# A change to a kernel

A Trainium2 kernel in raw Bass. Each change is traced through the code before it is run; then its result is given, and at the end why.

## The inputs

From the reference program:

~~~python
kernel_name = 'mk_perceiver_d1_seqx_r4_b6d09a'
~~~

The reference program's inputs, by name, type and shape:

~~~text
x: float32 [1, 128, 512]
ctx_2048: float32 [1, 12544, 512]
L0_xattn_Wq: float32 [512, 2048]
L0_xattn_Wk: float32 [512, 2048]
L0_xattn_Wv: float32 [512, 2048]
L0_xattn_Wo: float32 [2048, 512]
L0_attn_log_decay: float32 [16]
L0_attn_Wq: float32 [512, 512]
L0_attn_Wk: float32 [512, 512]
L0_attn_Wv: float32 [512, 512]
L0_attn_Wo: float32 [512, 512]
L0_attn_Wg1: float32 [512, 32]
L0_attn_Wg2: float32 [32, 512]
L0_attn_norm_w: float32 [512]
L0_ffn_w1: float32 [2048, 512]
L0_ffn_b1: float32 [2048]
L0_ffn_ln_g: float32 [2048]
L0_ffn_ln_b: float32 [2048]
L0_ffn_w2: float32 [512, 2048]
L0_ffn_b2: float32 [512]
~~~

## The kernel

This version passes the check below. Parts that the changes do not touch are left out, as marked.

~~~python
from contextlib import ExitStack
import concourse.bass as bass
from concourse import mybir
P = 128
D = 512
KC = D // P
H = 16
HD = 128
SKV = 12544
CT = 2
CW = CT * P
NCH = SKV // CW
CHW = KC * CW + CT * D
PW = CHW // H
QW = 4 * PW
F = 2048
AH = 16
AHD = D // AH
WP = 16
EPS = 1e-5
NP = H // 2
WIN = 3
RING = 4
BLK = 2 * P
SLOT = 2 * 7 * BLK
LAG = 2
# ... lines 27 to 32 stand in the diff
ALU = mybir.AluOpType
ACT = mybir.ActivationFunctionType
F32 = mybir.dt.float32
F16 = mybir.dt.float16
BF16 = mybir.dt.bfloat16
AX = mybir.AxisListType
def make_steps():
    steps = []
    for r in range(-1, NCH // WIN + 1):
        for e in range(NP):
            a = r * WIN + e * WIN // NP
            lo, hi = max(a, 0), min(a + WIN, NCH)
            if lo < hi:
                steps.append((e, lo, hi - lo))
    return steps
STEPS = make_steps()
NS = len(STEPS)
def user(c, last):
    of = [k for k, (_, a, w) in enumerate(STEPS) if a <= c < a + w]
    return of[-1] if last else of[0]
def make_splits():
    at = [-1 if c == 0 else user(c, False) - 2 if c < RING else user(c - RING, True) + 1 for c in range(NCH)]
    assert all(b - a >= 2 for a, b in zip(at, at[1:])) and all(user(c, False) - at[c] >= 2 for c in range(1, NCH))
    return at
# ... lines 57 to 70 left out
def perceiver_layer(nc, x_d, ctx_d, qk_d, vo_d, aw_d, wg1_d, wg2_d, w12_d, ld_d, normw_d, b1_d,
                    lng_d, lnb_d, b2_d, ident_d, diff_d, mask_d, out_d):
    es = ExitStack()
    with es:
        def sb(name, cols, dt=F32):
            return es.enter_context(nc.sbuf_tensor(name, [P, cols], dt))
        def pb(name, cols):
            return es.enter_context(nc.psum_tensor(name, [P, cols], F32))
# ... lines 79 to 84 stand in the diff
        nring = sb("nring", TRW)
        acc = sb("acc", H * D)
        stage = sb("stage", 8 * BLK)
        prob = sb("prob", 8 * WIN * P)
        pp = sb("pp", 2 * 7 * WIN * P, F16)
        pt = sb("pt", 2 * 2 * 7 * WIN * P, F16)
        part_e = sb("part_e", WIN * P)
        part_u = sb("part_u", WIN * P)
        part_v = sb("part_v", BLK)
        wst = sb("wst", 2 * D)
# ... lines 95 to 100 stand in the diff
        rsum = sb("rsum", H)
        alpha = sb("alpha", H)
        mx = sb("mx", 4)
        rl = sb("rl", 2)
        wabs = sb("wabs", 2 * WP)
        wsc = sb("wsc", 8)
        st = sb("st", 64)
        mhalf = sb("mhalf", AH)
# ... lines 109 to 115 stand in the diff
        ring_vo = bulk[:, VO:VO + NVO * SL]
        aw_q, lnbb = (pt[:, n * 2 * F:(n + 1) * 2 * F].bitcast(F32) for n in range(2))
        b2b, nwb = wst[:, 0:D], wst[:, D:2 * D]
        aw_k, aw_v, aw_o = (nring[:, n * KC * D:(n + 1) * KC * D] for n in range(3))
        xin, x1 = (nring[:, 3 * KC * D + n * D:3 * KC * D + (n + 1) * D] for n in range(2))
# ... lines 121 to 126 left out
        x2 = prob[:, 5 * D:6 * D]
        xt, qt = acc[:, 8 * D:9 * D], acc[:, 9 * D:9 * D + 2 * HD]
        def acc_of(h):
            at = (h + 4) % H * D
            return acc[:, at:at + D]
        def qk_place(i):
            return (i, 1) if i < 10 else ((0, 1, 2, 8, 9, 0)[i - 10], 2 + (i == 15))
        def qk_slot(i):
            n = qk_place(i)[0]
            if n >= 4:
                at = ring_slot((n - 2) // 2) * SLOT // 2
                return (bulk, nring)[n % 2][:, at:at + 2 * D]
            return (acc[:, 0:2 * D], wst[:, :], acc[:, 6 * D:8 * D], acc[:, 14 * D:16 * D])[n]
# ... lines 140 to 150 left out
        GROUP = 4
# ... lines 152 to 156 left out
        def t_moving(k, run, lo, blk, c):
            first, stride, n = run
            at = first * SLOT + ((lo * 7 + blk) * 2 + c) * P
# ... lines 160 to 162 left out
        def t_part(c, lo):
            at = ring_slot(c) * SLOT + lo * 7 * BLK
# ... lines 165 to 167 left out
        def q_part(e, lo, blk=0, n=1):
            at = 2 * TRW + ((e * 2 + lo) * 7 + blk) * BLK
            return bulk16[:, at:at + n * BLK]
        def n_part(c, lo, blk):
            at = ring_slot(c) * SLOT + (lo * 7 + blk) * BLK
            return nring16[:, at:at + BLK]
        ps_s = pb("ps_s", 1024)
        ps_t = pb("ps_t", 1024)
        ps_v = pb("ps_v", 1024)
        ps_w = pb("ps_w", 1024)
        ps_u, ps_a = ps_v[:, 0:D], ps_v[:, D:2 * D]
# ... lines 179 to 181 left out
        def h_turned(n):
            return (ps_t, ps_s)[n // 2][:, (n % 2) * D:(n % 2) * D + D // 2].bitcast(BF16)
        def h_bank(n):
            return (ps_s, ps_t)[n // 2][:, (n % 2) * D:(n % 2 + 1) * D]
# ... lines 186 to 189 left out
        def bank_a(k):
            return ps_s[:, D:D + cols(k)]
        def bank_e(k):
            return ps_s[:, D - cols(k):D]
        def bank_b(k):
            return ps_t[:, D - cols(k):D]
        def bank_d(k):
            return ps_t[:, D:D + cols(k)]
        def row_of(g):
            return (ps_w, ps_v)[g][:, D - BLK:D + BLK]
        def heads_of(k):
            return 2 * STEPS[k][0], 2 * STEPS[k][0] + 1
        def visit(k):
            return sum(e == STEPS[k][0] for e, _, _ in STEPS[:k])
# ... lines 204 to 214 stand in the diff
        in_vo = [sem(f"in_vo{k}") for k in range(NVO)]
        in_ctx = sem("in_ctx")
        in_nt = [sem(f"in_nt{g}") for g in range(2)]
# ... lines 218 to 223 stand in the diff
        in_bc = sem("in_bc")
        half_set = sem("half_set")
        dve = sem("dve")
        lnx = sem("lnx")
# ... lines 228 to 270 left out
        lo_done = sem("lo_done")
# ... lines 272 to 287 left out
        w_abs = sem("w_abs")
        w_sum = sem("w_sum")
        w_all = sem("w_all")
        w_step = sem("w_step")
        w_quant = sem("w_quant")
        dec_p = sem("dec_p")
# ... lines 294 to 300 stand in the diff
        o_cp = sem("o_cp")
        out_mm = sem("out_mm")
        x2_done = sem("x2_done")
        p_mm = sem("p_mm")
# ... lines 305 to 336 left out
        def p_at(k, g, lo=0, blk=0):
# ... lines 338 to 340 left out
        def pp_part(k, lo, blk, n=1):
            at = p_at(k, blk // GROUP, lo, blk % GROUP)
# ... lines 343 to 350 left out
        def nmax_of(k, g, before=0):
            at = (visit(k) - before) % 2 * H + heads_of(k)[g]
# ... lines 353 to 355 left out
        def q_piece(i):
            at = 0 if i % 2 else 2 * BLK
# ... lines 358 to 361 left out
        def _(sp):
            def load_qk(g):
                if g >= 10:
                    sp.wait_ge(qk_mm, (1, 2, 3, 9, 10, 11)[g - 10])
                sp.dma_start(qk_slot(g), qk_d[Q_ORDER[g]]).then_inc(in_qk[qk_place(g)[0]], 16)
            def load_ctx(c):
                if c:
                    sp.wait_ge(ctx_lo, 3 * c)
                for n, blk in enumerate((B11, B12, B21, B22)):
                    sp.dma_start(stage[:, blk * BLK:(blk + 1) * BLK].rearrange("p (c n) -> p c n", c=2),
                                 ctx_d[4 * c + n // 2].rearrange("p (c h n) -> p c h n", c=2, h=2)[:, :, n % 2]).then_inc(in_ctx, 16)
            def turn_n(c):
                sp.wait_ge(ctx_lo, 3 * (c + 1))
                if c >= RING:
                    sp.wait_ge(v4_done, user(c - RING, True) + 1)
                sp.dma_start_transpose(whole_slot(nring16, c).rearrange("p (t q) -> p t q", q=P),
                                       whole_slot(bulk16, c)).then_inc(in_nt[c % 2], 16)
            def turn_p(k, g):
                sp.wait_ge(lo_done, 5 * k + (2, 5)[g])
                if k >= LAG:
                    sp.wait_ge(v4_done, k - 1)
                at, n = p_at(k, g), (8, 6)[g] * cols(k)
                to = pt_at(k) + at
                sp.dma_start_transpose(pt[:, to:to + n].rearrange("p (t q) -> p t q", q=P), pp[:, at:at + n]).then_inc(in_pt[g], 16)
            sp.dma_start(xin0, x_d).then_inc(in_x, 16)
            sp.dma_start(ident[:, :], ident_d).then_inc(in_x, 16)
# ... lines 388 to 390 left out
            for g in range(2, 6):
                load_qk(g)
            load_ctx(1)
# ... lines 394 to 411 stand in the diff
            load_qk(12)
            for k in range(1, NS + 1):
                turn_p(k - 1, 0)
                turn_p(k - 1, 1)
                for c in range(1, NCH):
                    if SPLIT_AT[c] == k - 2:
# ... lines 418 to 433 stand in the diff
                    if SPLIT_AT[c] == k + 2:
                        load_ctx(c)
                if k == 3:
                    load_qk(13)
                    load_qk(14)
                elif k == 4:
                    load_qk(15)
            sp.wait_ge(s4_done, NS)
            sp.wait_ge(in_pt[1], 16 * NS)
            sp.dma_start(diff[:, :], diff_d).then_inc(in_const, 16)
            sp.dma_start(mask[:, :], mask_d).then_inc(in_const, 16)
            sp.dma_start(ld[:, :], ld_d.rearrange("(o n) -> o n", o=1).to_broadcast([P, AH])).then_inc(in_const, 16)
            sp.dma_start(wg1[:, :], wg1_d).then_inc(in_const, 16)
            sp.dma_start(wg2[0:AHD, :], wg2_d).then_inc(in_const, 16)
            for f in range(NVO, NVO + 3):
                load_vo(f)
            sp.wait_ge(v4_done, NS)
            sp.dma_start(aw_q, aw_d[0]).then_inc(in_aw, 16)
            for n, w in enumerate((aw_k, aw_v)):
                load_vo(NVO + 3 + n)
                sp.dma_start(w, aw_d[n + 1]).then_inc(in_aw2[n], 16)
            sp.dma_start(xin, x_d).then_inc(in_xr, 16)
            for f in range(NVO + 5, H):
                load_vo(f)
            sp.dma_start(aw_o, aw_d[3]).then_inc(in_aw2[2], 16)
            for n in range(2):
                sp.wait_ge(out_w[n], 16 * WP)
                sp.dma_start(tern[:, n * WP * D:(n + 1) * WP * D].rearrange("p (n d) -> p n d", d=D),
                             tern_d[n * WP:(n + 1) * WP].rearrange("n p d -> p n d")).then_inc(in_tern, 16)
            for dst, src, n in ((nwb, normw_d, D), (b1b, b1_d, F), (lngb, lng_d, F), (lnbb, lnb_d, F), (b2b, b2_d, D)):
                sp.dma_start(dst, src.rearrange("(o n) -> o n", o=1).to_broadcast([P, n])).then_inc(in_bc, 16)
            sp.wait_ge(res, 1)
            sp.dma_start(out_d, slot(15)).then_inc(stored, 16)
            sp.wait_ge(stored, 16)
        @block.gpsimd
        def _(pool):
# ... lines 470 to 475 left out
            def piece(t, n):
                return t[:, n * BLK:(n + 1) * BLK]
            sums_t = [4]
            def sum_t(j, at):
                pool.wait_ge(in_ctx, 64 * (j + 1))
                pool.wait_ge(s2_done, at + 1)
                for dst, a, b in T_SUMS:
                    nc.gpsimd.tensor_tensor(piece(stage, dst), piece(stage, a), piece(stage, b),
                                            ALU.subtract).then_inc(t_sum, 1)
# ... lines 485 to 487 left out
            def sums(k):
# ... lines 489 to 492 left out
                total = lsum[:, h:h + 2]
                for b, op in ((alpha, ALU.mult), (rsum, ALU.add)):
# ... lines 495 to 497 left out
            for k in range(NS):
                found = prep_at(k + 1)
                if k:
# ... lines 501 to 507 stand in the diff
            rsqrt_guess(2, st[:, 9:10], st[:, 8:9], 1)
            rsqrt_guess(3, st[:, 9:10], st[:, 8:9], 1)
            rsqrt_guess(4, st[:, 9:10], st[:, 8:9], 1)
            rsqrt_guess(5, st[:, 13:14], st[:, 12:13], 1)
        @block.scalar
        def _(act):
            act.wait_ge(ytp, 1)
            nc.scalar.activation(xt[:, :], ps_s[:, 0:D], ACT.Copy).then_inc(ytc, 1)
            def q_copy(ii):
# ... lines 517 to 519 left out
                nc.scalar.activation(qt[:, :], ps_c[:, BLK:2 * BLK], ACT.Copy).then_inc(q_cp, 1)
            def q_out(ii):
                q32_free(act, ii)
                for g, (bank, done) in enumerate(((ps_u, q_even), (ps_a, q_odd))):
                    act.wait_ge(qk_mm, 2 * ii + 1 + g)
                    nc.scalar.activation(q_piece(2 * ii + g), bank[:, :], ACT.Copy, scale=Q_SCALE).then_inc(done, 1)
            def q_hi_blocks(ii, at, n, done):
                act.wait_ge(q_even, ii + 1)
                act.wait_ge(q_odd, ii + 1)
                if at + n == 7:
# ... lines 530 to 532 left out
                nc.scalar.activation(q_part(STEPS[ii][0], 0, at, n), q_blocks(ii)[:, at * BLK:(at + n) * BLK], ACT.Copy).then_inc(done, 1)
            def q_hi_part(ii):
                q_hi_blocks(ii, 0, 7, q_hi)
            def split_hi(k):
# ... lines 537 to 540 left out
                if 0 < c < RING:
                    act.wait_ge(qk_mm, (6, 8, H)[c - 1])
                elif c:
                    turned(act, c - RING)
                nc.scalar.activation(t_part(c, 0), stage[:, 0:7 * BLK], ACT.Copy, scale=CTX_SCALE).then_inc(ctx_hi, 1)
            def exp_head(k, g):
                h = heads_of(k)[g]
                act.wait_ge(nm_done[g], k + 1)
                if k:
                    act.wait_ge(lo_done, 5 * k)
# ... lines 551 to 554 left out
                nc.scalar.activation(prob_of(k, g), scores_of(k, g), ACT.Exp, bias=nmax_of(k, g), scale=EXP_SCALE,
                                     accum_out=total).then_inc(exp_done[g], 1)
            def hi_part(k, blk, n, sums):
# ... lines 558 to 563 left out
                nc.scalar.activation(pp_part(k, 0, blk, n), prob_part(k, blk, n), ACT.Copy, scale=P_SCALE).then_inc(hi_done, 1)
            def value_a(k):
# ... lines 566 to 568 left out
                nc.scalar.activation(val_b, val_a, ACT.Copy).then_inc(va_copied, 1)
            def value_e_u(k):
                act.wait_ge(v5_done, k + 1)
                act.wait_ge(d_done, min(k + 1 + LAG, NS))
                nc.scalar.activation(part_e[:, 0:BLK], val_e, ACT.Copy).then_inc(ve_copied, 1)
# ... lines 574 to 576 left out
                nc.scalar.activation(part_v[:, :], val_b, ACT.Copy).then_inc(vu_copied, 1)
            def first_values(k):
                if k >= 4:
                    act.wait_ge(q_lo, 7 if k < 6 else NP)
                for g in (1, 0):
                    act.wait_ge((v4_done, ve_done)[g], k + 1)
                    nc.scalar.activation(acc_of(heads_of(k)[g]), row_of(g), ACT.Copy).then_inc(acc_done[g], 1)
            def score_a(k):
                act.wait_ge(s1_done, k + 1)
                nc.scalar.activation(bank_b(k), bank_a(k), ACT.Copy).then_inc(a_copied, 1)
            def score_e(k):
# ... lines 588 to 590 left out
                nc.scalar.activation(part_e[:, 0:cols(k)], bank_e(k), ACT.Copy).then_inc(e_copied, 1)
            def score_u(k):
                act.wait_ge(s6_done, k + 1)
                nc.scalar.activation(part_u[:, 0:cols(k)], bank_b(k), ACT.Copy).then_inc(u_copied, 1)
# ... lines 595 to 598 left out
            def step(k):
# ... lines 600 to 611 left out
                    q_hi_blocks(1, 3, 4, q_hi)
                elif k + 1 < NP:
                    q_hi_part(k + 1)
                if ii < NP:
# ... lines 616 to 626 stand in the diff
                if k >= LAG:
                    value_a(k - LAG)
                exp_head(k, 1)
                if k >= LAG:
# ... lines 631 to 650 left out
                if visit(k):
                    for g, h in enumerate(heads_of(k)):
                        last = nc.scalar.activation(alpha[:, h:h + 1], nmax_of(k, g, 1), ACT.Exp, bias=nmax_of(k, g), scale=-1.0)
                    last.then_inc(al_done, 1)
# ... lines 655 to 657 left out
            nc.scalar.activation(t_part(0, 0)[:, 0:3 * BLK], stage[:, 0:3 * BLK], ACT.Copy, scale=CTX_SCALE).then_inc(ctx_hi0, 1)
            q_copy(0)
            act.wait_ge(t_sum, 4)
            nc.scalar.activation(t_part(0, 0)[:, 3 * BLK:7 * BLK], stage[:, 3 * BLK:7 * BLK], ACT.Copy,
                                 scale=CTX_SCALE).then_inc(ctx_hi, 1)
            q_out(0)
            q_hi_blocks(0, 0, 3, q_hi0)
# ... lines 665 to 681 stand in the diff
            act.wait_ge(ytp, 2)
            nc.scalar.activation(slot(1), ps_t[:, 0:D], ACT.Copy).then_inc(ytc, 1)
            for n, src in enumerate((ps_s[:, 0:D], ps_s[:, D:2 * D])):
                act.wait_ge(p_mm, n + 1)
                nc.scalar.activation(slot(3 + 2 * n), src, ACT.Silu).then_inc(a_silu, 1)
            act.wait_ge(p_mm, 3)
            nc.scalar.activation(g1t[0:AHD, :], ps_u[0:AHD, 0:P], ACT.Copy).then_inc(g1_cp, 1)
# ... lines 689 to 691 left out
            nc.scalar.activation(slot(12), ps_b[:, :], ACT.Tanh, scale=0.5).then_inc(a_exp, 1)
            nc.scalar.activation(rl[0:1, 0:1], ident[0:1, 0:1], ACT.Sqrt)
            act.wait_ge(ms_inv, 1)
            nc.scalar.activation(ms[:, 2 * AH:3 * AH], ms[:, 3 * AH:4 * AH], ACT.Sqrt).then_inc(ms_root, 1)
            nc.scalar.activation(rl[0:1, 1:2], mhalf[0:1, 0:1], ACT.Gelu)
            act.wait_ge(at_mm, 1)
            for n in range(2):
                nc.scalar.activation(slot(1)[:, n * BLK:(n + 1) * BLK], ps_t[:, n * BLK:(n + 1) * BLK], ACT.Copy).then_inc(at_cp, 1)
            act.wait_ge(x2_read, 1)
            nc.scalar.activation(x2[:, :], ps_c[:, :], ACT.Copy).then_inc(x2_done, 1)
            act.wait_ge(f_tp, 1)
            nc.scalar.activation(prob[:, :].bitcast(BF16)[:, 0:D], ps_a[:, 0:D // 2].bitcast(BF16), ACT.Copy).then_inc(f_tc, 1)
            def h_tanh(n):
                act.wait_ge(h_mm, n + 1)
                act.wait_ge(h_seed, 4)
                nc.scalar.activation(slot(8 + n), h_bank(n), ACT.Tanh, scale=st[:, 50:51]).then_inc(h_exp, 1)
            h_tanh(0)
            h_tanh(1)
            for n in range(4):
                act.wait_ge(h_silu, n + 1)
                nc.scalar.activation(slot(4 + n), slot(8 + n), ACT.Gelu, scale=st[:, 50:51]).then_inc(h_gelu, 1)
                if n < 2:
                    h_tanh(n + 2)
            for n in range(4):
                act.wait_ge(h_norm, n + 1)
                nc.scalar.activation(slot(8 + n), slot(n), ACT.Square, accum_out=st[:, 20 + n:21 + n]).then_inc(h_sq, 1)
            def h_round(n):
                act.wait_ge(f2_q, n + 1)
                nc.scalar.activation(h_bits(n), slot(n), ACT.Copy, bias=-MAGIC).then_inc(f2_b, 1)
            def h_copy(n):
                act.wait_ge(f2_tp, n + 1)
                nc.scalar.activation(h_rows_t(n), h_turned(n), ACT.Copy).then_inc(f2_tc[0], 1)
# ... lines 724 to 730 left out
        def _(v):
            chain = [0]
            def link(ins):
                chain[0] += 1
                ins.then_inc(dve, 1)
                v.wait_ge(dve, chain[0])
# ... lines 737 to 776 left out
            def q_lo_part(ii):
                v.wait_ge(q_hi, ii + 1)
                nc.vector.tensor_tensor(q_part(STEPS[ii][0], 1, 0, 7), q_blocks(ii), q_part(STEPS[ii][0], 0, 0, 7),
                                        ALU.subtract).then_inc(q_lo, 1)
            PIECES = ((0, 3), (3, 2), (5, 2))
            def split_lo(k, n):
# ... lines 783 to 785 left out
                at, m = PIECES[n][0] * BLK, PIECES[n][1] * BLK
# ... lines 787 to 790 left out
                nc.vector.scalar_tensor_tensor(t_part(c, 1)[:, at:at + m], stage[:, at:at + m], CTX_SCALE,
                                               t_part(c, 0)[:, at:at + m], ALU.mult, ALU.subtract).then_inc(ctx_lo, 1)
            maxima = [0]
            def add_and_max(k, g):
# ... lines 795 to 797 left out
                nc.vector.tensor_tensor_reduce(dst, a, b[:, 0:cols(k)], 1.0, (mx[:, 0:1], LOWEST)[g], ALU.add, ALU.max,
                                               accum_out=mx[:, 2 + g:3 + g]).then_inc(done, 1)
# ... lines 800 to 802 left out
            def nm_head(k, g):
# ... lines 804 to 811 left out
                else:
                    nc.vector.tensor_scalar(nmax_of(k, g), whole, -EXP_SCALE, None, ALU.mult).then_inc(nm_done[g], 1)
            def prob_sum(k, n):
                dst, a, b, op = ((S1, V21, V22, ALU.add), (S3, V21, V11, ALU.subtract),
                                 (S2, S1, V11, ALU.subtract), (S4, S2, V12, ALU.subtract))[n]
                if n == 0:
                    v.wait_ge(exp_done[0], k + 1)
                    if k:
                        v.wait_ge(lo_done, 5 * k)
# ... lines 821 to 825 left out
            def lo_part(k, blk, n, place):
                v.wait_ge(hi_done, 5 * k + place)
                nc.vector.scalar_tensor_tensor(pp_part(k, 1, blk, n), prob_part(k, blk, n), P_SCALE, pp_part(k, 0, blk, n),
                                               ALU.mult, ALU.subtract).then_inc(lo_done, 1)
            def add_values(k, g):
# ... lines 831 to 834 left out
                nc.vector.scalar_tensor_tensor(acc_of(h), acc_of(h), alpha[:, h:h + 1], row_of(g), ALU.mult,
                                               ALU.add).then_inc(acc_done[g], 1)
            def value_sum_d(k):
# ... lines 838 to 840 left out
                    v.wait_ge(acc_done[0], k)
                nc.vector.tensor_tensor(val_d, val_b, part_e[:, 0:BLK], ALU.subtract).then_inc(vd_done, 1)
            def value_sum_e(k):
# ... lines 844 to 856 stand in the diff
                    nc.vector.tensor_scalar(piece, piece, -MAGIC, 1.0, ALU.add, ALU.min).then_inc(w_step, 1)
                else:
# ... lines 859 to 864 stand in the diff
                    split_lo(k, 0)
                if k == 0:
                    q_lo_plain(1)
# ... lines 868 to 878 left out
                elif k == 1:
# ... lines 880 to 889 left out
                    q_four_sums(k + 2)
                if k > LAG and put_off(k - LAG):
                    value_sum_d(k - LAG)
# ... lines 893 to 899 stand in the diff
                if k == QUANT_AT - 1:
                    v.wait_ge(w_all, 1)
                    link(nc.vector.tensor_scalar(wsc[:, 6:8], wsc[:, 2:4], 1.0 / (F * D), 1e-5, ALU.mult, ALU.max))
                    link(nc.vector.reciprocal(wsc[:, 4:6], wsc[:, 6:8]))
                prob_sum(k, 0)
                split_lo(k, 1)
                quant(k, 0)
                for n in range(1, 4):
# ... lines 908 to 913 stand in the diff
                    value_sum_e(k - LAG)
                lo_part(k, V22, 3, 1)
                lo_part(k, S1, 1, 2)
# ... lines 917 to 927 left out
            for n, (dst, a, b) in enumerate(T_SUMS):
                nc.vector.tensor_tensor(*(stage[:, m * BLK:(m + 1) * BLK] for m in (dst, a, b)), ALU.subtract).then_inc(t_sum, 1)
# ... lines 930 to 936 left out
            for k in range(NS - 1):
                step(k)
            def norm_head(f):
                h = Q_ORDER[f]
                final = last_step(h // 2)
# ... lines 942 to 961 stand in the diff
            diff3 = diff[:, :].rearrange("p (o t) -> p o t", o=1).to_broadcast([P, 4, P])
            mask3 = mask[:, :].rearrange("p (o t) -> p o t", o=1).to_broadcast([P, 4, P])
# ... lines 964 to 969 stand in the diff
                    value_sum_d(k)
                    value_sum_e(k)
                    add_values(k, 1)
                    add_values(k, 0)
                if 4 <= f < 8:
                    v.wait_ge(in_const, 16 * 5)
                    nc.vector.tensor_tensor(dec3[:, f - 4], diff3, ld3[:, f - 4].to_broadcast([P, 4, P]), ALU.mult).then_inc(dec_p, 1)
                elif 10 <= f < 14:
                    v.wait_ge(dec_e, 1)
# ... lines 979 to 985 stand in the diff
                v.wait_ge(sc_mm, j + 1)
                src = (ps_s[:, 0:D], ps_s[:, D:2 * D], ps_t[:, 0:D], ps_t[:, D:2 * D])[j]
                nc.vector.tensor_tensor(slot(8 + j), src, decay[:, j * D:(j + 1) * D], ALU.mult).then_inc(sc_dec, 1)
            for n, src in enumerate((ps_u, ps_a)):
                v.wait_ge(ao_mm, n + 1)
                nc.vector.tensor_copy(slot(15)[:, n * BLK:(n + 1) * BLK], src[:, 0:BLK]).then_inc(ao_cp, 1)
            v.wait_ge(a_exp, 1)
            v.wait_ge(ao_tp, 1)
            link(nc.vector.scalar_tensor_tensor(slot(13), slot(12), 1.0, ps_t[:, 0:D], ALU.add, ALU.mult))
            link(nc.vector.tensor_tensor(slot(14), slot(13), slot(13), ALU.mult))
            link(nc.vector.tensor_reduce(ms[:, 0:AH], slot(14).rearrange("p (h e) -> p h e", h=AH), AX.X, ALU.add))
            link(nc.vector.tensor_scalar(ms[:, AH:2 * AH], ms[:, 0:AH], 0.25 / AHD, EPS, ALU.mult, ALU.add))
            nc.vector.reciprocal(ms[:, 3 * AH:4 * AH], ms[:, AH:2 * AH]).then_inc(ms_inv, 1)
            v.wait_ge(in_bc, 16 * 5)
            nc.vector.scalar_tensor_tensor(slot(13), slot(13), 0.5, nwb, ALU.mult, ALU.mult)
            refine(ms[:, 2 * AH:3 * AH], ms[:, AH:2 * AH], ms[:, 0:AH])
            nc.vector.tensor_tensor(slot(14).rearrange("p (h e) -> p h e", h=AH),
                                    slot(13).rearrange("p (h e) -> p h e", h=AH),
                                    ms[:, 2 * AH:3 * AH].rearrange("p (h o) -> p h o", o=1).to_broadcast([P, AH, AHD]),
                                    ALU.mult).then_inc(an_done, 1)
            def row_factors(f):
                link(nc.vector.tensor_scalar(st[:, 17:18], st[:, 17:18], f, 1e-5, ALU.mult, ALU.max))
                link(nc.vector.reciprocal(st[:, 18:19], st[:, 17:18]))
                link(nc.vector.tensor_scalar(st[:, 18:19], st[:, 18:19], 127.0, f, ALU.mult, ALU.mult))
            def to_8_bits(y):
                link(nc.vector.tensor_scalar(y, y, st[:, 18:19], MAGIC, ALU.mult, ALU.add))
                return nc.vector.tensor_scalar(y, y, MAGIC + 127.0, MAGIC - 128.0, ALU.min, ALU.max)
            def back_factor(w):
                link(nc.vector.tensor_scalar(st[:, 19:20], st[:, 17:18], 1.0 / 127.0, wsc[:, 6 + w:7 + w], ALU.mult,
# ... lines 1015 to 1019 left out
            nc.vector.tensor_scalar(st[:, 8:9], st[:, 7:8], 1.0 + EPS, EPS * EPS, ALU.mult, ALU.add).then_inc(lnx, 1)
            nc.vector.tensor_scalar(y, ps_c[:, :], st[:, 6:7], None, ALU.subtract).then_inc(x2_read, 1)
# ... lines 1022 to 1026 left out
            nc.vector.tensor_scalar(slot(2)[:, 0:D // 2].bitcast(BF16), y, -MAGIC, None, ALU.add).then_inc(f_q, 1)
# ... lines 1028 to 1031 left out
            for n in range(4):
                nc.vector.tensor_scalar(h_bank(n), b1b[:, n * D:(n + 1) * D], st[:, 51:52], None, ALU.mult).then_inc(h_seed, 1)
            v.wait_ge(x2_done, 1)
            nc.vector.tensor_tensor(slot(14), x2[:, :], b2b, ALU.add).then_inc(x2_b2, 1)
            def h_silu_of(n):
                v.wait_ge(h_exp, n + 1)
                nc.vector.scalar_tensor_tensor(slot(8 + n), slot(8 + n), 1.0, h_bank(n), ALU.add,
                                               ALU.mult).then_inc(h_silu, 1)
# ... lines 1040 to 1052 left out
            for n in range(4):
                last = nc.vector.scalar_tensor_tensor(slot(n), slot(4 + n), st[:, 6:7], lngb[:, n * D:(n + 1) * D],
# ... lines 1055 to 1082 left out
        def _(pe):
            mm = nc.tensor.matmul
            def transposes(dst, src, n, idn):
                for k in range(n):
                    last = nc.tensor.transpose(dst[:, k * P:(k + 1) * P], src[:, k * P:(k + 1) * P], idn[:, :])
                return last
            pe.wait_ge(dve, 1)
            def seed(n, bank):
                for _ in range(n):
                    for c in range(KC):
                        mm(bank[:, c * P:(c + 1) * P], identb[:, :], identb[:, :], start=(c == 0), stop=(c == KC - 1),
                           skip_group_check=True)
# ... lines 1095 to 1100 left out
            def q_heads(ii):
                if ii >= 5:
                    pe.wait_ge(acc_done[0], ii - 4)
                for i in (2 * ii, 2 * ii + 1):
                    w = qk_slot(i)
                    pe.wait_ge(in_qk[qk_place(i)[0]], 16 * qk_place(i)[1])
                    for c in range(KC):
                        last = mm(ps_c[:, BLK + (i % 2) * HD:BLK + (i % 2 + 1) * HD], w[:, c * HD:(c + 1) * HD], xt[:, c * P:(c + 1) * P],
                                  start=(c == 0), stop=(c == KC - 1), skip_group_check=True)
                last.then_inc(q_mm, 1)
            def q_prime(i):
# ... lines 1112 to 1117 left out
                for c in range(KC):
                    last = mm((ps_u, ps_a)[i % 2][:, c * P:(c + 1) * P], w[:, D + c * P:D + (c + 1) * P],
                              qt[:, (i % 2) * HD:(i % 2 + 1) * HD], start=True, stop=True)
                last.then_inc(qk_mm, 1)
            def product(k, dst, a, b, first, last):
                e = STEPS[k][0]
                for c in range(2):
                    for qlo, tlo in ((0, 0), (0, 1), (1, 0)):
                        at = 0
# ... lines 1127 to 1172 left out
            def step(k):
                _, a, w = STEPS[k]
                if k == 0:
                    pe.wait_ge(q_lo0, 1)
                elif k == 1:
                    pe.wait_ge(q_lo0, 2)
                elif k < NP:
                    pe.wait_ge(q_lo, k + 1)
                if k:
                    pe.wait_ge(exp_done[0], k)
                pe.wait_ge(ctx_lo, 3 * (a + w))
                ii = k + 2
                product(k, bank_a(k), A11, B11, True, False).then_inc(s1_done, 1)
                if k > LAG and put_off(k - LAG - 1):
                    last_value(k - LAG - 1)
                if k < 2:
                    pe.wait_ge(q_lo, k + 1)
                product(k, bank_e(k), S1, T1, True, False).then_inc(s5_done, 1)
                pe.wait_ge(a_copied, k + 1)
                product(k, bank_b(k), S2, T2, False, False).then_inc(s6_done, 1)
                product(k, bank_a(k), A12, B21, False, True).then_inc(s2_done, 1)
                if ii < NP:
                    q_heads(ii)
                pe.wait_ge(u_copied, k + 1)
                product(k, bank_b(k), S3, T3, False, False).then_inc(s7_done, 1)
                pe.wait_ge(e_copied, k + 1)
                product(k, bank_e(k), S4, B22, False, True).then_inc(s3_done, 1)
                if ii < NP:
                    q_prime(2 * ii)
                pe.wait_ge(d_done, k + 1)
                product(k, bank_b(k), A22, T4, False, True).then_inc(s4_done, 1)
                if ii < NP:
                    q_prime(2 * ii + 1)
                if k >= LAG:
                    values(k - LAG)
            for ii in range(2):
                q_heads(ii)
                seed(1, ps_b)
                q_prime(2 * ii)
                q_prime(2 * ii + 1)
# ... lines 1213 to 1225 stand in the diff
                if f >= 2:
# ... lines 1227 to 1240 stand in the diff
            for f in range(1, H):
                if f + 1 < H:
                    turn(f + 1)
                finish(f)
                if f in (1, 2):
                    values(NS - 3 + f)
                if f == 3:
                    pe.wait_ge(acc_done[1], NS)
                    pe.wait_ge(acc_done[0], NS)
# ... lines 1250 to 1254 left out
            add_out(H - 2)
            add_out(H - 1)
            def keep_warm(n, *banks):
                for i in range(n):
                    mm(banks[i % len(banks)], identb[:, :], wter[:, 0:D], start=True, stop=True)
            keep_warm(14, ps_s[:, 0:D])
            pe.wait_ge(ydone, 2)
            transposes(ps_t, acc, KC, ident).then_inc(ytp, 1)
            pe.wait_ge(ytc, 2)
            yt = slot(1)
            for n, (w, s) in enumerate(((aw_q, in_aw), (aw_k, in_aw2[0]))):
                pe.wait_ge(s, 16)
                for e in range(KC):
                    for c in range(KC):
                        last = mm(ps_s[:, n * D + e * P:n * D + (e + 1) * P], w[:, c * D + e * P:c * D + (e + 1) * P],
                                  yt[:, c * P:(c + 1) * P], start=(c == 0), stop=(c == KC - 1))
                last.then_inc(p_mm, 1)
            for c in range(KC):
                last = mm(ps_u[0:AHD, 0:P], wg1[:, c * AHD:(c + 1) * AHD], yt[:, c * P:(c + 1) * P], start=(c == 0),
                          stop=(c == KC - 1))
            last.then_inc(p_mm, 1)
            pe.wait_ge(a_silu, 2)
            for e in range(4):
                for j in range(4):
                    last = mm(h_bank(j)[:, e * P:(e + 1) * P],
                              slot(5)[AHD * j:AHD * (j + 1), e * P:(e + 1) * P],
                              slot(3)[AHD * j:AHD * (j + 1), e * P:(e + 1) * P], start=True, stop=True)
                    if e == 3:
                        last.then_inc(sc_mm, 1)
            pe.wait_ge(in_aw2[1], 16)
            for c in range(KC):
                last = mm(ps_a[:, :], yt[:, c * P:(c + 1) * P], aw_v[:, c * D:(c + 1) * D], start=(c == 0),
                          stop=(c == KC - 1))
            last.then_inc(p_mm, 1)
            pe.wait_ge(g1_cp, 1)
            mm(ps_b[:, :], g1t[0:AHD, :], wg2[0:AHD, :], start=True, stop=True).then_inc(p_mm, 1)
            pe.wait_ge(a_silu, 3)
            pe.wait_ge(sc_dec, 4)
            for e in range(4):
                for j in range(4):
                    h = 4 * e + j
                    last = mm((ps_u, ps_a)[e // 2][AHD * j:AHD * (j + 1), e % 2 * P:(e % 2 + 1) * P],
                              slot(7)[:, h * AHD:(h + 1) * AHD], slot(8 + j)[:, e * P:(e + 1) * P], start=True, stop=True)
                if e % 2:
                    last.then_inc(ao_mm, 1)
            for n in range(2):
                pe.wait_ge(ao_cp, n + 1)
                last = transposes(ps_t[:, n * BLK:(n + 1) * BLK], slot(15)[:, n * BLK:(n + 1) * BLK], 2, ident)
            last.then_inc(ao_tp, 1)
# ... lines 1304 to 1311 left out
            for c in range(KC):
                pe.wait_ge(at_cp, c // 2 + 1)
                last = mm(ps_c[:, :], slot(1)[:, c * P:(c + 1) * P], aw_o[:, c * D:(c + 1) * D], start=False,
                          stop=(c == KC - 1))
            last.then_inc(ap_mm, 1)
            def second(n):
                pe.wait_ge(f2_tc[n // 3], n + 1 if n < 3 else 1)
                for k in range(4):
                    c = 4 * n + k
                    last = mm(ps_c[:, :], h_rows_t(n)[:, k * P:(k + 1) * P], tern[:, WP * D + c * D:WP * D + (c + 1) * D],
# ... lines 1322 to 1330 left out
            for n in range(4):
                pe.wait_ge(h_seed, n + 1)
                for c in range(KC):
                    last = mm(h_bank(n), rows_t[:, c * P:(c + 1) * P], tern[:, c * F + n * D:c * F + (n + 1) * D],
# ... lines 1335 to 1351 left out
            last = second(3)
# ... lines 1353 to 1402 left out
~~~

## The check

Each version is built for the chip and then run in the instruction-level simulator with its race detector on. The run must end, and the outputs must be finite and agree with the reference within bounds. A version can fail by a data race, a semaphore race, a deadlock, NaN or inf, wrong values, a read of memory that it has not written, or a refusal by the build. The simulator fills memory that was never written with NaN and refuses most reads of bytes that still belong to an earlier tile.

## Change 1, to the kernel above

~~~diff
--- before.py
+++ after.py
@@ -27,6 +27,9 @@
 CTX_SCALE = 4.0
 Q_SCALE = 16.0
 P_SCALE = 2.0 ** 14
+U_SCALE = 16.0
+W_SCALE = 64.0
+O_SCALE = 64.0
 EXP_SCALE = float(HD) ** -0.5 / (CTX_SCALE * Q_SCALE)
 MAGIC = 1.5 * 2.0 ** 23
 LOWEST = -3.0e38
@@ -79,6 +82,7 @@
         def sem(name):
             return es.enter_context(nc.semaphore(name))
         tern_d = nc.dram_tensor("tern_d", [2 * WP, P, D], BF16, kind="Internal").ap()
+        vo16_d = nc.dram_tensor("vo16_d", [2 * H, P, 2 * D], F16, kind="Internal").ap()
         TRW = 7 * BLK * RING
         QSW = 7 * BLK
         bulk = sb("bulk", TRW + NP * QSW)
@@ -95,6 +99,7 @@
         wter = sb("wter", 2 * D, BF16)
         ident = sb("ident", P)
         identb = sb("identb", P, BF16)
+        identh = sb("identh", P, F16)
         ld = sb("ld", AH)
         nmax = sb("nmax", 2 * H)
         lsum = sb("lsum", H)
@@ -109,7 +114,8 @@
         bulk16 = bulk[:, :].bitcast(F16)
         nring16 = nring[:, :].bitcast(F16)
         SL = 2 * D
-        un, ut, ot = prob[:, 2 * D:4 * D], prob[:, 4 * D:6 * D], part_u[:, 0:3 * P]
+        un, ut, ot = (t.bitcast(F16) for t in (prob[:, 2 * D:4 * D], prob[:, 4 * D:6 * D], part_u[:, 0:3 * P]))
+        halves = wter[:, :].bitcast(F16)
         VO, NVO = TRW + 3 * QSW, 8
         tern = bulk[:, 0:WP * D].bitcast(BF16)
         b1b, lngb = (bulk[:, WP * D + n * F:WP * D + (n + 1) * F] for n in range(2))
@@ -204,11 +210,17 @@
         def alphas(k):
             return sum(visit(i) > 0 for i in range(k + 1))
         def vo_slot(f):
-            return ring_vo[:, (f % NVO) * SL:(f % NVO + 1) * SL]
+            return ring_vo[:, (f % NVO) * SL:(f % NVO + 1) * SL].bitcast(F16)
+        def un_part(f, lo, n=1):
+            at = (f % 2) * 2 * D + lo * D
+            return un[:, at:at + n * D]
+        def ot_part(f, lo):
+            at = (f % 3) * 2 * P + lo * P
+            return ot[:, at:at + P]
         def last_step(e):
             return max(k for k, step in enumerate(STEPS) if step[0] == e)
         Q_ORDER = [h for k in range(NP) for h in heads_of(k)]
-        ABS_AT, QUANT_AT = 10, 50
+        ABS_AT, VO_AT, QUANT_AT = 10, 28, 62
         in_x = sem("in_x")
         in_const = sem("in_const")
         in_qk = [sem(f"in_qk{k}") for k in range(10)]
@@ -218,6 +230,9 @@
         in_pt = [sem(f"in_pt{g}") for g in range(2)]
         in_w = [sem(f"in_w{k}") for k in range(2)]
         out_w = [sem(f"out_w{k}") for k in range(2)]
+        vo_hi = sem("vo_hi")
+        vo_lo = sem("vo_lo")
+        out_v = sem("out_v")
         in_tern = sem("in_tern")
         in_aw = sem("in_aw")
         in_aw2 = [sem(f"in_aw2{n}") for n in range(3)]
@@ -294,7 +309,10 @@
         dec_e = sem("dec_e")
         dec_m = sem("dec_m")
         rl_done = sem("rl_done")
-        un_done = sem("un_done")
+        rl_scaled = sem("rl_scaled")
+        un_hi = sem("un_hi")
+        un_lo = sem("un_lo")
+        o_hi = sem("o_hi")
         ut_mm = sem("ut_mm")
         ut_cp = sem("ut_cp")
         o_mm = sem("o_mm")
@@ -394,18 +412,33 @@
             for g in range(6, 10):
                 load_qk(g)
             def load_w(n):
-                if n >= 2 * WP + 2:
-                    sp.wait_ge(w_quant, n - 2 * WP - 1)
-                elif n >= 2:
+                if n >= 2:
                     sp.wait_ge(w_abs, n - 1)
-                sp.dma_start(wst[:, (n % 2) * D:(n % 2 + 1) * D], w12_d[n % (2 * WP)]).then_inc(in_w[n % 2], 16)
+                sp.dma_start(wst[:, (n % 2) * D:(n % 2 + 1) * D], w12_d[n]).then_inc(in_w[n % 2], 16)
+            def load_halves(m):
+                if m >= 2:
+                    sp.wait_ge(vo_lo, m - 1)
+                else:
+                    sp.wait_ge(w_abs, 2 * WP - 1 + m)
+                sp.dma_start(wst[:, (m % 2) * D:(m % 2 + 1) * D],
+                             vo_d[Q_ORDER[m // 2]][:, (m % 2) * D:(m % 2 + 1) * D]).then_inc(in_w[m % 2], 16)
+            def store_halves(m):
+                sp.wait_ge(vo_lo, m + 1)
+                sp.dma_start(vo16_d[m], halves).then_inc(out_v, 16)
+            def load_quant(n):
+                if n >= 2:
+                    sp.wait_ge(w_quant, n - 1)
+                else:
+                    sp.wait_ge(vo_lo, 2 * H - 1 + n)
+                sp.dma_start(wst[:, (n % 2) * D:(n % 2 + 1) * D], w12_d[n]).then_inc(in_w[n % 2], 16)
             def store_w(n):
                 sp.wait_ge(w_quant, n + 1)
                 sp.dma_start(tern_d[n], wter[:, (n % 2) * D:(n % 2 + 1) * D]).then_inc(out_w[n % 2], 16)
             def load_vo(f):
                 if f >= NVO:
                     sp.wait_ge(out_mm, f - NVO + 1)
-                sp.dma_start(vo_slot(f), vo_d[Q_ORDER[f]]).then_inc(in_vo[f % NVO], 16)
+                sp.dma_start(vo_slot(f).rearrange("p (n d) -> p n d", n=2),
+                             vo16_d[2 * f:2 * f + 2].rearrange("n p d -> p n d")).then_inc(in_vo[f % NVO], 16)
             turn_n(0)
             load_qk(10)
             load_qk(11)
@@ -418,16 +451,22 @@
                         turn_n(c)
                 if k == last_step(5) + 1:
                     sp.wait_ge(s4_done, last_step(5) + 1)
+                    sp.wait_ge(out_v, 16 * 2 * H)
                     for f in range(5):
                         load_vo(f)
                 if k == last_step(7) + 1:
                     sp.wait_ge(s4_done, last_step(7) + 1)
                     for f in range(5, NVO):
                         load_vo(f)
-                if 0 <= k - ABS_AT + 1 < 2 * WP:
-                    load_w(k - ABS_AT + 1)
+                if 0 <= k - ABS_AT + 1 < WP:
+                    load_w(2 * (k - ABS_AT + 1))
+                    load_w(2 * (k - ABS_AT + 1) + 1)
+                if 0 <= k - VO_AT - 1 < 2 * H:
+                    store_halves(k - VO_AT - 1)
+                if 0 <= k - VO_AT + 1 < 2 * H:
+                    load_halves(k - VO_AT + 1)
                 if 0 <= k - QUANT_AT + 1 < 4 * WP and (k - QUANT_AT) % 2:
-                    load_w(2 * WP + (k - QUANT_AT + 1) // 2)
+                    load_quant((k - QUANT_AT + 1) // 2)
                 if 0 <= k - QUANT_AT - 1 < 4 * WP and (k - QUANT_AT) % 2:
                     store_w((k - QUANT_AT - 1) // 2)
                 for c in range(2, NCH):
@@ -501,7 +540,7 @@
                     sums(k - 1)
                 if found is not None:
                     sum_t(found, k)
-                if k == ABS_AT + 2 * WP + 1:
+                if k == ABS_AT + WP + 1:
                     pool.wait_ge(w_sum, 1)
                     nc.gpsimd.partition_all_reduce(wsc[:, 2:4], wsc[:, 0:2], P, bass.bass_isa.ReduceOp.add).then_inc(w_all, 1)
             sums(NS - 1)
@@ -616,11 +655,18 @@
                     q_copy(ii)
                 if k <= NP:
                     split_hi(k)
-                if 0 <= k - ABS_AT < 2 * WP:
-                    n = k - ABS_AT
-                    piece = wst[:, (n % 2) * D:(n % 2 + 1) * D]
-                    act.wait_ge(in_w[n % 2], 16 * (n // 2 + 1))
-                    nc.scalar.activation(piece, piece, ACT.Abs, accum_out=wabs[:, n:n + 1]).then_inc(w_abs, 1)
+                if 0 <= k - ABS_AT < WP:
+                    for n in (2 * (k - ABS_AT), 2 * (k - ABS_AT) + 1):
+                        piece = wst[:, (n % 2) * D:(n % 2 + 1) * D]
+                        act.wait_ge(in_w[n % 2], 16 * (n // 2 + 1))
+                        nc.scalar.activation(piece, piece, ACT.Abs, accum_out=wabs[:, n:n + 1]).then_inc(w_abs, 1)
+                if 0 <= k - VO_AT < 2 * H:
+                    m = k - VO_AT
+                    act.wait_ge(in_w[m % 2], 16 * (WP + m // 2 + 1))
+                    if m:
+                        act.wait_ge(out_v, 16 * m)
+                    nc.scalar.activation(halves[:, 0:D], wst[:, (m % 2) * D:(m % 2 + 1) * D], ACT.Copy,
+                                         scale=W_SCALE).then_inc(vo_hi, 1)
                 exp_head(k, 0)
                 if ii < NP:
                     q_out(ii)
@@ -665,17 +711,29 @@
             q_copy(1)
             q_hi_blocks(0, 3, 4, q_hi)
             q_out(1)
-            for k in range(NS):
+            for k in range(NS - 1):
                 step(k)
+            def norm_hi(f):
+                act.wait_ge(rl_scaled, f + 1)
+                if f >= 2:
+                    act.wait_ge(ut_mm, f - 1)
+                else:
+                    act.wait_ge(lo_done, 5 * (NS - 1))
+                nc.scalar.activation(un_part(f, 0), acc_of(Q_ORDER[f]), ACT.Copy, scale=rl[:, f % 2:f % 2 + 1]).then_inc(un_hi, 1)
+            norm_hi(0)
+            norm_hi(1)
+            step(NS - 1)
             for f in range(H):
                 act.wait_ge(ut_mm, f + 1)
                 if f >= 2:
                     act.wait_ge(o_mm, f - 1)
-                nc.scalar.activation(ut[:, (f % 2) * D:(f % 2 + 1) * D], ps_s[:, (f % 2) * D:(f % 2 + 1) * D],
-                                     ACT.Copy).then_inc(ut_cp, 1)
+                nc.scalar.activation(ut[:, (f % 2) * 2 * D:(f % 2 + 1) * 2 * D],
+                                     ps_s[:, (f % 2) * D:(f % 2 + 1) * D].bitcast(F16), ACT.Copy).then_inc(ut_cp, 1)
                 if f in (2, 3):
                     value_a(NS - 4 + f)
                     value_e_u(NS - 4 + f)
+                if f + 2 < H:
+                    norm_hi(f + 2)
                 if f == 8:
                     act.wait_ge(dec_p, 4)
                     nc.scalar.activation(decay[:, :], decay[:, :], ACT.Exp).then_inc(dec_e, 1)
@@ -844,13 +902,20 @@
                 v.wait_ge(v3_done, k + 1)
                 v.wait_ge(vu_copied, k + 1)
                 nc.vector.tensor_tensor(val_e, part_v[:, :], val_e, ALU.subtract).then_inc(ve_done, 1)
+            def halves_lo(k):
+                m = k - VO_AT
+                if not 0 <= m < 2 * H:
+                    return
+                v.wait_ge(vo_hi, m + 1)
+                nc.vector.scalar_tensor_tensor(halves[:, D:2 * D], wst[:, (m % 2) * D:(m % 2 + 1) * D], W_SCALE,
+                                               halves[:, 0:D], ALU.mult, ALU.subtract).then_inc(vo_lo, 1)
             def quant(k, m):
                 if not 0 <= k - QUANT_AT < 4 * WP or (k - QUANT_AT) % 2:
                     return
                 n = (k - QUANT_AT) // 2
                 piece = wst[:, (n % 2) * D:(n % 2 + 1) * D]
                 if m == 0:
-                    v.wait_ge(in_w[n % 2], 16 * (WP + n // 2 + 1))
+                    v.wait_ge(in_w[n % 2], 16 * (2 * WP + n // 2 + 1))
                     nc.vector.tensor_scalar(piece, piece, wsc[:, 4 + n // WP:5 + n // WP], MAGIC, ALU.mult, ALU.add).then_inc(w_step, 1)
                 elif m == 1:
                     v.wait_ge(w_step, 2 * n + 1)
@@ -859,6 +924,8 @@
                     v.wait_ge(w_step, 2 * n + 2)
                     if n >= 2:
                         v.wait_ge(out_w[n % 2], 16 * (n // 2))
+                    else:
+                        v.wait_ge(out_v, 16 * 2 * H)
                     nc.vector.tensor_scalar(wter[:, (n % 2) * D:(n % 2 + 1) * D], piece, -1.0, None, ALU.max).then_inc(w_quant, 1)
             def step(k):
                 if k > NP:
@@ -893,7 +960,7 @@
                     value_sum_e(k - LAG)
                 if k <= NP:
                     split_lo(k, 0)
-                if k == ABS_AT + 2 * WP + 1:
+                if k == ABS_AT + WP + 1:
                     v.wait_ge(w_abs, 2 * WP)
                     nc.vector.tensor_reduce(wsc[:, 0:2], wabs[:, :].rearrange("p (m n) -> p m n", m=2), AX.X,
                                             ALU.add).then_inc(w_sum, 1)
@@ -908,6 +975,7 @@
                     prob_sum(k, n)
                 split_lo(k, 2)
                 quant(k, 1)
+                halves_lo(k)
                 if k >= LAG and not put_off(k - LAG):
                     value_sum_d(k - LAG)
                 if k >= LAG and not visit(k - LAG) and not put_off(k - LAG):
@@ -942,20 +1010,31 @@
                 v.wait_ge(l_done, 2 * alphas(final))
                 for g in range(2):
                     v.wait_ge(acc_done[g], final + 1)
-                nc.vector.reciprocal(rl[:, f % 2:f % 2 + 1], lsum[:, h:h + 1]).then_inc(rl_done, 1)
+                factor = rl[:, f % 2:f % 2 + 1]
+                if f >= 2:
+                    v.wait_ge(un_hi, f - 1)
+                nc.vector.reciprocal(factor, lsum[:, h:h + 1]).then_inc(rl_done, 1)
                 v.wait_ge(rl_done, f + 1)
-                if f >= 2:
-                    v.wait_ge(ut_mm, f - 1)
-                nc.vector.tensor_scalar(un[:, (f % 2) * D:(f % 2 + 1) * D], acc_of(h), rl[:, f % 2:f % 2 + 1],
-                                        1.0 / (P_SCALE * CTX_SCALE), ALU.mult, ALU.mult).then_inc(un_done, 1)
+                nc.vector.tensor_scalar(factor, factor, U_SCALE / (P_SCALE * CTX_SCALE), None, ALU.mult).then_inc(rl_scaled, 1)
+            def norm_lo(f):
+                v.wait_ge(un_hi, f + 1)
+                nc.vector.scalar_tensor_tensor(un_part(f, 1), acc_of(Q_ORDER[f]), rl[:, f % 2:f % 2 + 1], un_part(f, 0),
+                                               ALU.mult, ALU.subtract).then_inc(un_lo, 1)
             def o_copy(f):
+                src = ps_t[:, (f % 2) * D:(f % 2) * D + P]
+                factor = O_SCALE / (U_SCALE * W_SCALE)
                 v.wait_ge(o_mm, f + 1)
                 if f >= 3:
                     v.wait_ge(out_mm, f - 2)
-                nc.vector.tensor_copy(ot[:, (f % 3) * P:(f % 3 + 1) * P], ps_t[:, (f % 2) * D:(f % 2) * D + P]).then_inc(o_cp, 1)
+                nc.vector.tensor_scalar(ot_part(f, 0), src, factor, None, ALU.mult).then_inc(o_hi, 1)
+                v.wait_ge(o_hi, f + 1)
+                nc.vector.scalar_tensor_tensor(ot_part(f, 1), src, factor, ot_part(f, 0), ALU.mult, ALU.subtract).then_inc(o_cp, 1)
             v.wait_ge(lo_done, 5 * (NS - 1))
+            link(nc.vector.tensor_copy(identh[:, :], ident[:, :]))
             norm_head(0)
             norm_head(1)
+            norm_lo(0)
+            norm_lo(1)
             step(NS - 1)
             dec3 = decay[:, :].rearrange("p (j e t) -> p j e t", j=4, e=4)
             ld3 = ld[:, :].rearrange("p (e j o) -> p j e o", e=4, o=1)
@@ -964,6 +1043,7 @@
             for f in range(H):
                 if f + 2 < H:
                     norm_head(f + 2)
+                    norm_lo(f + 2)
                 o_copy(f)
                 if f in (1, 2):
                     k = NS - 3 + f
@@ -979,7 +1059,7 @@
                     nc.vector.tensor_tensor(dec3[:, f - 10], dec3[:, f - 10], mask3, ALU.mult).then_inc(dec_m, 1)
             v.wait_ge(out_mm, H)
             v.wait_ge(in_xr, 16)
-            link(nc.vector.tensor_tensor(x1[:, :], ps_u[:, :], xin[:, :], ALU.add))
+            link(nc.vector.scalar_tensor_tensor(x1[:, :], ps_u[:, :], 1.0 / (O_SCALE * W_SCALE), xin[:, :], ALU.mult, ALU.add))
             layer_norm(x1[:, :], slot(0))
             v.wait_ge(dec_m, 4)
             for j in range(4):
@@ -1213,13 +1293,14 @@
             for k in range(NS):
                 step(k)
             def turn(f):
-                pe.wait_ge(un_done, f + 1)
+                pe.wait_ge(un_lo, f + 1)
                 pe.wait_ge(exp_done[0], NS)
                 if f >= 2:
                     pe.wait_ge(ut_cp, f - 1)
-                transposes(ps_s[:, (f % 2) * D:(f % 2 + 1) * D], un[:, (f % 2) * D:(f % 2 + 1) * D], KC, ident).then_inc(ut_mm, 1)
+                transposes(ps_s[:, (f % 2) * D:(f % 2 + 1) * D].bitcast(F16), un_part(f, 0, 2), 2 * KC, identh).then_inc(ut_mm, 1)
             def finish(f):
                 w = vo_slot(f)
+                u = ut[:, (f % 2) * 2 * D:(f % 2 + 1) * 2 * D]
                 pe.wait_ge(in_vo[f % NVO], 16 * (f // NVO + 1))
                 pe.wait_ge(exp_done[1], NS)
                 pe.wait_ge(ut_cp, f + 1)
@@ -1227,14 +1308,18 @@
                     pe.wait_ge(o_cp, f - 1)
                 for c in range(KC):
                     half = (c + 2) % KC
-                    last = mm(ps_t[:, (f % 2) * D:(f % 2) * D + HD], w[:, half * HD:(half + 1) * HD],
-                              ut[:, (f % 2) * D + c * P:(f % 2) * D + (c + 1) * P], start=(c == 0), stop=(c == KC - 1))
+                    for wlo, ulo in ((0, 0), (0, 1), (1, 0)):
+                        last = mm(ps_t[:, (f % 2) * D:(f % 2) * D + HD], w[:, wlo * D + half * HD:wlo * D + (half + 1) * HD],
+                                  u[:, ulo * D + c * P:ulo * D + (c + 1) * P], start=(c == 0 and wlo == 0 and ulo == 0),
+                                  stop=(c == KC - 1 and wlo == 1))
                 last.then_inc(o_mm, 1)
             def add_out(f):
                 w = vo_slot(f)
                 pe.wait_ge(o_cp, f + 1)
-                mm(ps_u[:, :], ot[:, (f % 3) * P:(f % 3 + 1) * P], w[:, D:2 * D], start=(f == 0), stop=(f == H - 1),
-                   skip_group_check=True).then_inc(out_mm, 1)
+                for olo, wlo in ((0, 0), (0, 1), (1, 0)):
+                    last = mm(ps_u[:, :], ot_part(f, olo), w[:, (2 + wlo) * D:(3 + wlo) * D], start=(f == 0 and olo == 0 and wlo == 0),
+                              stop=(f == H - 1 and olo == 1), skip_group_check=True)
+                last.then_inc(out_mm, 1)
             turn(0)
             turn(1)
             finish(0)
~~~

### Trace

1. Hunks in order.
   - Constants: three scales.
   - DRAM `vo16_d` [32, P, 1024] F16.
   - SBUF `identh`, [P, 128] F16.
   - `un`, `ut`, `ot` become F16 views of the same bytes; `halves` views `wter`.
   - `vo_slot`, `un_part`, `ot_part`; `VO_AT`=28, `QUANT_AT`=62.
   - Semaphores `vo_hi`, `vo_lo`, `out_v`, `rl_scaled`, `un_hi`, `un_lo`, `o_hi`; `un_done` goes.
   - SP: `load_w` twice per step; `load_halves`, `store_halves`, `load_quant`; `load_vo` reads `vo16_d`.
   - Pool and DVE: the sum moves to step 27.
   - ACT: two Abs per step, the high halves, `norm_hi`, an F16 `ut` copy.
   - DVE: `halves_lo`, `quant` counts, `norm_head`/`norm_lo`, `o_copy`, `x1` scaling.
   - PE: F16 transposes into `ps_s`, three-term products into `ps_t` and `ps_u`.

2. Step numbers. NCH=49. Round r=-1 gives 5 steps (e=3..7), rounds 0..15 give 128, r=16 gives 3, so NS=136. `last_step` is 128..132 for e=3..7 and 133..135 for e=0..2. `Q_ORDER` starts 6,7,8. The last step has w=1.

3. Abs phase. `load_w(2j)` is issued in SP iteration k=j+9 and waits `w_abs`≥2j-1, which is piece 2j-2, in ACT step 9+j=k. Can SP block ACT? That piece was loaded in iteration k-1, and the printed SP work after it in iteration k is the load of a later chunk (`SPLIT_AT[c] == k + 2`). It closes. Last trip: k=24 loads pieces 30 and 31, ACT step 25 consumes them, and DVE waits `w_abs` 32 at step 27. `wst` also held query weight 11, consumed around PE step 3; iteration 9 follows `turn_p(8)`, so the second early load is safe as well.

4. Halves phase. `load_halves(0)` waits `w_abs`≥31 (piece 30, slot 0); m=1 waits 32. For m≥2, `vo_lo`≥m-1 means m-2 was read by DVE, and DVE had waited `vo_hi`. `in_w` per slot is 16 loads of weights, then m//2+1, matching `16 * (WP + m // 2 + 1)`. m=0: 272; m=31: 512.
   Within `halves`, ACT waits `out_v`≥16m before writing the high part, and store m-1 waited `vo_lo`≥m. So the DVE read and the DMA read are both finished before the overwrite. The low part inherits that through `vo_hi`.
   Can two stores in flight fill `out_v` together, the Trainium skill's DMA page warning? Store m needs `vo_lo` m+1, which needs ACT's wait on `out_v` 16m. They are serial.

5. Cycle in that phase? ACT step k waits for the store in SP iteration k, behind `turn_p(k-1)`. That needs `lo_done` of step k-1 and `v4_done`≥k-2, that is values(k-3), done in PE step k-1 or, when put off, after the first product of PE step k. That product waits `exp_done[0]`≥k and earlier context pieces, nothing from ACT step k. The body of `last_value` is left out. On the printed lines the chain points backwards: value_sum_d(k-3) falls in DVE step k-1 either way. No cycle appears.

6. Quant phase. `load_quant(0)` at k=61 waits `vo_lo`≥31 (m=30, slot 0); n=1 waits 32. `in_w` count is `2 * WP + n // 2 + 1`: 16 weight plus 16 half loads per slot. n=0: 33·16, correct. The last quant is step 124, last store k=125. `wter` writes for n<2 wait `out_v`≥512, so the last stored half is not overwritten.

7. `vo16_d` reads. SP waits `out_v` 512 at k=131 before any `load_vo`; the last store is at k=60. Layout: row 2f is first-half hi|lo, row 2f+1 second-half hi|lo; the slot is 2048 F16 in 1024 fp32 columns. `finish` uses `wlo * D + half * HD` and `add_out` uses `(2 + wlo) * D`: both match. Reload f≥8 waits `out_mm`, placed on the last of the three products.

8. Tail sharing of `rl`. `norm_head(f)` waits `un_hi`≥f-1 before rewriting column f%2. The DVE reader `norm_lo(f-2)` is earlier on the same engine, and for f≥3 `o_copy(f-3)` had waited an `o_mm` that follows `turn(f-2)` on PE, hence that `un_lo`. The reciprocal is waited through `rl_done`, the scaled value reaches ACT through `rl_scaled`, and `norm_lo` waits `un_hi`. No stale scalar.

9. `un` bytes. `norm_hi(f)` waits `ut_mm`≥f-1; for f<2 it waits `lo_done` 675, all readers of `prob` through step 134. Does step 135 write over them? It has w=1; the old code wrote the same `prob` columns before that step. The body of `prob_of` is left out, but eight blocks of 128 columns end at 1024, where `un` begins.

10. Tail deadlock. DVE waits `un_hi` before step 135; ACT supplies it after step 134, waiting `rl_scaled`, whose `norm_head(0)` needs `acc_done` 129, earlier values. In the loop: DVE f=1 does norm_head(3), ACT f=1 does norm_hi(3), DVE finishes norm_lo(3), and o_copy(1) waits finish(1), which needs only `ut_cp` 2. ACT f=2 waits turn(2), ahead of values(134) on PE, then serves value_a(134). f=2 repeats with values(135). f=13 requests head 5, final step 135, long finished. At f=8 ACT issues norm_hi(10) before waiting `dec_p` 4, which DVE supplies by f=7. It advances.

11. PE and PSUM. Eight 128-column F16 transposes are 1024·2=2048 bytes: one bank exactly, with aligned pairs, as the skill's PSUM page requires. `identh` is written before `norm_head(0)` and PE waits `un_lo`. In `finish` start is set once and the last product has wlo=1; `add_out` likewise with olo=1. `o_copy` has one PSUM input per instruction; `o_hi` orders hi before lo, and `o_cp` follows the second read of `ps_t`. `ot` is 768 F16, parts at 0,256,512 plus 128.

12. Scales. u is 16×, W 64×, so `ps_t` holds 1024·o; the factor 64/1024 gives 64·o; the product with 64·W is divided by 4096 in `x1`. Three terms leave about 2^-22 relative error. F16 range would require |o| near 1000 to overflow. Values hold.

13. Space. Columns in bytes: bulk 86016, nring 28672, acc 32768, stage 8192, prob 12288, pp 10752, pt 21504, part_e and part_u 3072, part_v 1024, wst 4096, wter 2048, ident 512, identb 256: 211200. Small ones: ld 64, nmax 128, lsum 64, rsum 64, alpha 64, mx 16, rl 8, wabs 128, wsc 32, st 256, mhalf 64: 888. With `identh` 256 the total is 212344, under about 212,800 bytes by about 450. It fits, narrowly. `Copy` with a [P,1] scale agrees with the skill's ScalarE page, which gives scale as a per-partition operand.

14. Weighing. No fault was found. The riskiest new access is the single `halves` buffer, written by two engines and stored by DMA every step; `act.wait_ge(out_v, 16 * m)` closes it. Residual doubt lies in the thin space margin and the left-out `last_value`. The forecast is a pass.

Verdict before the run: it passes the check (chance of passing: 80 in 100).

### Result

The version passed the check.

## Why change 1 passed

A near version deadlocked:

~~~text
DeadlockException: Deadlock detected!
simulate(): machine quiescent with 39 timeline(s) still parked — deadlock:
  core 0 I-10377: parked on SemWait { wait: SyncWait { sync_type: semaphore, id: 213, ant_name: Some("rl_scaled"), wait_mode: sem_ge_imm, wait_value: Some(5), wait_reg: None }, receive_overhead_ns: 4 }
  core 0 I-1612: parked on SemWait { wait: SyncWait { sync_type: semaphore, id: 221, ant_name: Some("out_mm"), wait_mode: sem_ge_imm, wait_value: Some(1), wait_reg: None }, receive_overhead_ns: 0 }
[cut]
~~~

From that version to this one:

~~~diff
--- before.py
+++ after.py
@@ -730,9 +730,9 @@
                 nc.scalar.activation(ut[:, (f % 2) * 2 * D:(f % 2 + 1) * 2 * D],
                                      ps_s[:, (f % 2) * D:(f % 2 + 1) * D].bitcast(F16), ACT.Copy).then_inc(ut_cp, 1)
-                if f + 2 < H:
-                    norm_hi(f + 2)
                 if f in (2, 3):
                     value_a(NS - 4 + f)
                     value_e_u(NS - 4 + f)
+                if f + 2 < H:
+                    norm_hi(f + 2)
                 if f == 8:
                     act.wait_ge(dec_p, 4)
~~~

The easiest break is the ACT tail loop. At f=2 and f=3 it must feed the last value sums before it asks DVE for another factor. The code places `value_a(NS - 4 + f)` and `value_e_u(NS - 4 + f)` ahead of `norm_hi(f + 2)`.

The near version has `norm_hi(f + 2)` first. At f=2 that is `norm_hi(4)`, which stops at `act.wait_ge(rl_scaled, f + 1)` with value 5, exactly the wait in the message. The fifth `rl_scaled` comes from `norm_head(4)`, issued by DVE in its f=2 trip. DVE must first finish its f=1 trip, where k = NS - 3 + 1 = 134 and `value_sum_d(134)` reads `part_e`. ACT writes that in `value_e_u(134)`, now behind `norm_hi(4)`. ACT and DVE wait on each other. The waits at the head of `value_sum_d` are left out, so the exact semaphore DVE parks on is not shown.

The parked `out_mm` 1 fits SP in `load_vo(8)`, likely a consequence.

The rule comes from the code: each engine issues in order, so a wait may not stand before the work its producer needs.

On a chip. No chip run of this version is shown, and a pass in the simulator leaves that open.

The trace in hindsight. The forecast was right. Step 10 decided it: it has ACT at f=2 serve `value_a(134)` after turn(2), and DVE reach norm_head(3) before that. It did not spell out that `norm_hi(4)` must come second, and step 14 ranked `halves` as riskiest instead of this order. The "only" in step 10 is too strong: the printed `finish(1)` also waits `in_vo[1]` and `exp_done[1]` 136 and stands behind `turn(2)` on PE, none of which needs the last value sums. Recounting confirms NS=136, `rl_scaled` order, the `in_w` and `out_v` counts, and 212344 bytes for the printed buffers. The result settles the doubt about the space margin; the run settles that about the put-off `last_value`, in the simulator only. Steps 5 and 9 rested on left-out bodies (`last_value`, `prob_of`), and step 13 on the assumption that the left-out lines allocate no further buffer.

To carry over. When a change moves work between engines in a tail loop, check for each new wait that its producer's earlier trips do not need an instruction standing behind that wait on the waiting engine, especially in trips with extra conditional work.
